# A change to a kernel

A Trainium2 kernel in raw Bass. Each change is traced through the code before it is run; then its result is given, and at the end why.

## The inputs

The reference program's inputs, by name, type and shape:

~~~text
x: float32 [4, 1024, 512]
ctx_1024: float32 [4, 1601, 512]
mask_1x1xSxS2_ik0: int32 [1, 1, 1024, 1601]
L0_attn_k: float32 [1, 2048, 512]
L0_attn_v: float32 [1, 2048, 512]
L0_attn_scale_factor: float32 [1]
L0_attn_dropout_p: float32 [1]
L0_xattn_Wq_w: float32 [512, 512]
L0_xattn_Wq_b: float32 [512]
L0_xattn_Wk_w: float32 [512, 512]
L0_xattn_Wk_b: float32 [512]
L0_xattn_Wv_w: float32 [512, 512]
L0_xattn_Wv_b: float32 [512]
L0_xattn_Wo_w: float32 [512, 512]
L0_xattn_Wo_b: float32 [512]
L0_ffn_w_shared_in: float32 [512, 1024]
L0_ffn_w_shared_out: float32 [512, 512]
L0_ffn_w1_shared: float32 [512, 1024]
L0_ffn_w2: float32 [8, 512, 512]
L0_ffn_w_gate: float32 [512, 8]
L0_ffn_gate_bias: float32 [8]
~~~

## The kernel

This version passes the check below. Parts that the changes do not touch are left out, as marked.

~~~python
import concourse.bass as bass
from concourse import mybir
from concourse.alu_op_type import AluOpType as ALU
from contextlib import ExitStack
import itertools
import numpy as np
F32 = mybir.dt.float32
F32R = mybir.dt.float32r
BF16 = mybir.dt.bfloat16
I32 = mybir.dt.int32
U32 = mybir.dt.uint32
ACT = mybir.ActivationFunctionType
# ... lines 13 to 15 left out
B, S, D = 4, 1024, 512
TOK = B * S
DC = D // P
T1 = 2048
T1C = T1 // P
# ... lines 21 to 23 left out
BANK = 512
# ... lines 25 to 33 left out
def allocator(ctx, nc, tag):
    def sb(name, shape, dt=F32):
        return ctx.enter_context(nc.sbuf_tensor(f"{tag}_{name}", shape, dt))
    def ps(name, shape, dt=F32):
        return ctx.enter_context(nc.psum_tensor(f"{tag}_{name}", shape, dt))
    def sem(name):
        return nc.alloc_semaphore(f"{tag}_{name}")
    return sb, ps, sem
def clear_semaphores(nc, earlier):
    nc.clear_and_free_semaphores(nc.allocated_since(earlier))
    nc.all_engine_barrier()
def make_identity(nc, ident, ident_b):
    with ExitStack() as ctx:
        _, _, sem = allocator(ctx, nc, "id")
        made = sem("made")
        with nc.Block() as block:
            @block.gpsimd
            def _(pool):
                pool.memset(ident[:, :], 0.0).then_inc(made, 1)
                pool.wait_ge(made, 1)
                pool.affine_select(out=ident[:, :], in_=ident[:, :], compare_op=ALU.not_equal,
                                   fill=1.0, base=0, pattern=[[-1, P]], channel_multiplier=1).then_inc(made, 1)
                pool.wait_ge(made, 2)
                pool.tensor_copy(ident_b[:, :], ident[:, :]).then_inc(made, 1)
def tokens(ap):
    return ap.rearrange("(t p) n -> t p n", p=P)
def one(ap, i):
    return ap[ds(i, 1)].squeeze(0)
def self_attention(nc, ident, x, k, v, x1, opening, weights, context):
    NB = T1 // BANK
    KB = BANK // P
    tiles = TOK // P
    SPREAD = B
    rows_of_scale = x.rearrange("b (j r) n -> b j r n", j=NB)[:, :, 0, :]
    k_t, v_t = tokens(k[0]), tokens(v[0])
    x_t, x1_t = tokens(x.rearrange("b s n -> (b s) n")), tokens(x1)
    with ExitStack() as ctx:
        sb, ps, sem = allocator(ctx, nc, "sa")
        kT = opening.keys
        vs = [sb(f"v_{part}", [P, T1C, D], F32R) for part in ("high", "low")]
        scale = sb("scale", [P, B, NB, D])
        x_norm, x_add = sb("x_norm", [P, D]), sb("x_add", [P, D])
        normed = sb("normed", [P, D])
        nT = [sb(f"nT_{part}", [P, DC, P], F32R) for part in ("high", "low")]
        scaled, prob = [opening.rows[:, n, :, :] for n in range(2)]
        pT = [sb(f"pT_{part}", [P, T1C, P], F32R) for part in ("high", "low")]
        out = sb("out", [P, D])
        stats, mean_var, var, rstd, power = sb("stats", [P, 6]), sb("mean_var", [P, 2]), sb("var", [P, 1]), sb("rstd", [P, 1]), sb("power", [P, 1])
# ... lines 82 to 88 stand in the diff
        last_ps = [scores[:, n, :].rearrange("p (c n) -> p c n", n=P) for n in range(NB)]
        nT_ps = ps("nT_ps", [P, DC, P])
# ... lines 91 to 97 stand in the diff
        weights_in, rows_in = [sem(f"weights_in{i}") for i in range(len(weights))], sem("rows_in")
        next_rows_in = sem("next_rows_in")
        last_turned, last_high, last_low = sem("last_turned"), sem("last_high"), sem("last_low")
        scale_stat, scale_root, scale_ready = sem("scale_stat"), sem("scale_root"), sem("scale_ready")
        norm_in = sem("norm_in")
        add_in = sem("add_in")
        stored = sem("stored")
        constant = sem("constant")
        stat = sem("stat")
        root = sem("root")
        normal = sem("normal")
        turned = sem("turned")
        nT_high, nT_low = sem("nT_high"), sem("nT_low")
        scored = sem("scored")
        scaled_to = sem("scaled_to")
        peak = sem("peak")
        exped = sem("exped")
        p_turned = sem("p_turned")
        pT_high, pT_low = sem("pT_high"), sem("pT_low")
        weighed = sem("weighed")
# ... lines 118 to 127 stand in the diff
            if n < GROUPS_W:
                return scale[:, n // DC, n % DC, :]
            return opening.rows[:, 0, n - GROUPS_W, :]
        def last_target(part, n):
            if n < GROUPS_W:
                return opening.weights[n // DC][part][:, :, n % DC * P:(n % DC + 1) * P]
            r = n - GROUPS_W
            return opening.cT[part][:, :, r * P:(r + 1) * P]
        with nc.Block() as block:
            @block.sync
            def _(sp):
                def load_norm(t):
                    sp.wait_ge(normal, t + 2)
                    sp.dma_start(x_norm[:, :], one(x_t, t)).then_inc(norm_in, 16)
                def load_add(t):
                    sp.wait_ge(summed, t + 2)
                    sp.dma_start(x_add[:, :], one(x_t, t)).then_inc(add_in, 16)
                def store(t):
# ... lines 146 to 172 stand in the diff
                    load_norm(t + 3)
                    load_add(t + 1)
                    store(t + 1)
                sp.wait_ge(scaled_to, NB * (tiles - S // P) + NB + 1)
                for w, weight in enumerate(weights):
                    sp.dma_start(scale[:, w, :, :], weight.rearrange("(r p) n -> p r n", p=P)).then_inc(weights_in[w], 16)
                for t in (tiles - 2, tiles - 1):
                    load_add(t)
                    if t == tiles - 1:
                        sp.wait_ge(exped, tiles + 2)
                        sp.dma_start(opening.rows[:, 0, 0:FULL, :],
                                     context[0][0:FULL * P, :].rearrange("(r p) n -> p r n", p=P)).then_inc(rows_in, 16)
                        sp.wait_ge(p_turned, NB * tiles + NB + 1)
                        sp.dma_start(opening.rows[:, 1, 0:FULL, :],
                                     context[0][FULL * P:2 * FULL * P, :].rearrange("(r p) n -> p r n", p=P)).then_inc(next_rows_in, 16)
                    store(t)
                sp.wait_ge(next_rows_in, 16)
                sp.wait_ge(stored, 16 * (tiles + 2))
            @block.gpsimd
            def _(pool):
                pool.sem_inc(root, 2)
                pool.memset(power[:, :], -0.5).then_inc(constant, 1)
                pool.wait_ge(constant, 1)
                pool.memset(scale_power[:, :], -0.5).then_inc(constant, 1)
                pool.wait_ge(constant, 2)
                def step(t):
                    pool.wait_ge(stat, t + 1)
                    pool.tensor_tensor(rstd[:, :], var[:, :], power[:, :], ALU.pow).then_inc(root, 1)
                def scale_step(b):
# ... lines 202 to 210 stand in the diff
                for b in range(1, B):
                    step(b + 1)
                    scale_step(b)
                with pool.Fori(0, tiles - B - 1) as t:
                    step(t + B + 1)
            @block.tensor
            def _(pe):
                def turn(t):
                    pe.wait_ge(normal, t + 3)
                    pe.wait_ge(nT_low, t)
                    for dc in range(DC):
                        last = pe.transpose(nT_ps[:, dc, :], normed[:, dc * P:(dc + 1) * P], ident[:, :])
                    last.then_inc(turned, 1)
                def turn_k(i):
                    wait_raw(pe, i)
                    if i >= len(k_ps):
                        pe.wait_ge(k_low, i - len(k_ps) + 1)
                    for dc in range(DC):
                        last = pe.transpose(k_ps[i % len(k_ps)][:, dc, :], raw[i % RAWS][:, dc * P:(dc + 1) * P], ident[:, :])
                    last.then_inc(k_turned, 1)
                def score(t, j):
                    if j == 0:
                        pe.wait_ge(nT_low, t + 1)
                    pe.wait_ge(scaled_to, NB * (t - 1) + j + 2 + NB)
                    for dc in range(DC):
                        last = matmul3(pe, scores[:, j, :], [n[:, dc, :] for n in nT],
                                       [kt[:, dc, j * BANK:(j + 1) * BANK] for kt in kT], dc == 0, dc == DC - 1)
                    last.then_inc(scored, 1)
                def turn_p(t, j):
                    if j == 0:
                        pe.wait_ge(exped, t + 3)
                    pe.wait_ge(pT_low, NB * t + j + 2)
                    for n in range(KB):
                        last = pe.transpose(pT_ps[j % 2][:, n, :], prob[:, j, n * P:(n + 1) * P], ident[:, :])
                    last.then_inc(p_turned, 1)
                def weigh(t, j):
                    if j == 0:
                        pe.wait_ge(summed, t + 2)
                    if isinstance(t, int) and t == 0 and j == 0:
                        wait_v_split(pe)
                    pe.wait_ge(pT_low, NB * t + j + 4)
                    for n in range(j * KB, (j + 1) * KB):
                        last = matmul3(pe, o_ps[:, :], [p[:, n, :] for p in pT], [w[:, n, :] for w in vs],
                                       n == 0, n == T1C - 1)
                    if j == NB - 1:
                        last.then_inc(weighed, 1)
                def turn_last(n):
                    if n == 0:
                        pe.wait_ge(scaled_to, NB * tiles + NB + 1)
                    if n < GROUPS_W and n % DC == 0:
                        pe.wait_ge(weights_in[n // DC], 16)
                    if n == GROUPS_W:
                        pe.wait_ge(rows_in, 16)
                    if n >= NB:
                        pe.wait_ge(last_low, n - NB + 1)
                    for dc in range(DC):
                        last = pe.transpose(last_ps[n % NB][:, dc, :], last_source(n)[:, dc * P:(dc + 1) * P], ident[:, :])
                    last.then_inc(last_turned, 1)
                def tile(t, ahead):
                    if ahead >= 1:
                        for j in range(NB - 1):
                            score(t + 1, j)
                    turn_p(t, 0)
                    turn_p(t, 1)
                    if ahead >= 1:
                        score(t + 1, NB - 1)
                    if ahead >= 2:
                        turn(t + 2)
                    for j in range(NB):
                        weigh(t, j)
                        if j + 2 < NB:
                            turn_p(t, j + 2)
                        for n in range(FULL) if ahead == 0 else ():
                            turn_last(FULL * j + n)
                    for n in range(FULL * NB, LAST_GROUPS) if ahead == 0 else ():
                        turn_last(n)
# ... lines 287 to 301 stand in the diff
                    tile(t + 1, 2)
                tile(tiles - 2, 1)
                tile(tiles - 1, 0)
            @block.scalar
            def _(act):
                def high_n(t):
                    act.wait_ge(turned, t + 3)
                    act.activation(nT[0][:, :, :], nT_ps[:, :, :], ACT.Copy).then_inc(nT_high, 1)
                def exp(t):
                    act.wait_ge(p_turned, NB * t + 1 + NB)
                    act.wait_ge(peak, t + 3)
                    act.activation(prob[:, :, :], scaled[:, :, :], ACT.Exp, bias=neg_max[:, 0:1],
                                   accum_out=total[:, 0:1]).then_inc(exped, 1)
                def high_p(t, j):
                    if j == 0:
                        act.wait_ge(weighed, t + 2)
                    act.wait_ge(p_turned, NB * t + j + 2 + NB)
                    act.activation(pT[0][:, j * KB:(j + 1) * KB, :], pT_ps[j % 2][:, :, :], ACT.Copy).then_inc(pT_high, 1)
                def high_last(n):
                    act.wait_ge(last_turned, n + 1)
                    act.activation(last_target(0, n), last_ps[n % NB], ACT.Copy).then_inc(last_high, 1)
                def tile(t, ahead):
                    high_p(t, 0)
                    high_p(t, 1)
                    if ahead >= 2:
                        high_n(t + 2)
                    for j in (2, 3):
                        high_p(t, j)
                        for n in range(FULL) if ahead == 0 else ():
                            high_last(FULL * (j - 2) + n)
                    for n in range(2 * FULL, LAST_GROUPS) if ahead == 0 else ():
                        high_last(n)
                    if ahead >= 1:
                        exp(t + 1)
                def high_k(i):
                    act.wait_ge(k_turned, i + 1)
                    act.activation(kT[0][:, :, i * P:(i + 1) * P], k_ps[i % len(k_ps)], ACT.Copy).then_inc(k_high, 1)
                def high_v(i):
                    wait_raw(act, T1C + i)
                    act.activation(vs[0][:, i, :], raw[(T1C + i) % RAWS], ACT.Copy).then_inc(v_high, 1)
                act.sem_inc(exped, 2)
                for i in range(T1C):
                    high_k(i)
                    if i == KB - 1:
# ... lines 346 to 355 stand in the diff
                tile(tiles - 1, 0)
            @block.vector
            def _(dve):
                def normalize(t):
                    dve.wait_ge(norm_in, 16 * (t + 1))
                    dve.wait_ge(root, t + 2)
                    dve.bn_stats(stats[:, :], x_norm[:, :])
                    dve.drain()
                    dve.bn_aggr(mean_var[:, :], stats[:, :])
                    dve.drain()
                    dve.tensor_scalar_add(var[:, :], mean_var[:, 1:2], EPS).then_inc(stat, 1)
                    dve.wait_ge(turned, t + 2)
                    dve.wait_ge(root, t + 3)
                    dve.tensor_scalar(normed[:, :], x_norm[:, :], mean_var[:, 0:1], rstd[:, 0:1],
                                      ALU.subtract, ALU.mult).then_inc(normal, 1)
                def low_n(t):
                    dve.wait_ge(nT_high, t + 1)
                    dve.tensor_tensor(nT[1][:, :, :], nT_ps[:, :, :], words(nT[0][:, :, :]), ALU.subtract).then_inc(nT_low, 1)
                def scale_block(t, j):
                    if j == 0:
                        dve.wait_ge(exped, t + 2)
                    dve.wait_ge(scored, NB * t + j + 1)
                    batch = scale[:, ds(t // (S // P), 1), j, :].squeeze(1)
                    if isinstance(t, int) and t == 0:
                        dve.wait_ge(scale_ready, 1)
                    dve.tensor_tensor(scaled[:, j, :], scores[:, j, :], batch, ALU.mult).then_inc(scaled_to, 1)
                def row_max(t):
                    dve.wait_ge(scaled_to, NB * (t + 1) + 1 + NB)
                    dve.tensor_reduce(neg_max[:, 0:1], scaled[:, :, :], AX.XY, ALU.max, negate=True).then_inc(peak, 1)
                def low_p(t, j):
                    dve.wait_ge(pT_high, NB * t + j + 1)
                    dve.tensor_tensor(pT[1][:, j * KB:(j + 1) * KB, :], pT_ps[j % 2][:, :, :],
                                      words(pT[0][:, j * KB:(j + 1) * KB, :]), ALU.subtract).then_inc(pT_low, 1)
                def invert(t):
                    dve.wait_ge(summed, t + 2)
                    dve.wait_ge(exped, t + 3)
                    dve.reciprocal(inv_total[:, :], total[:, :]).then_inc(inverse, 1)
                def add(t):
                    dve.wait_ge(weighed, t + 3)
                    dve.wait_ge(inverse, t + 1)
                    dve.wait_ge(add_in, 16 * (t + 1))
                    dve.wait_ge(stored, 16 * (t + 2))
                    dve.scalar_tensor_tensor(out[:, :], o_ps[:, :], inv_total[:, 0:1], x_add[:, :],
                                             ALU.mult, ALU.add).then_inc(summed, 1)
                def low_k(i):
                    dve.wait_ge(k_high, i + 1)
                    dve.tensor_tensor(kT[1][:, :, i * P:(i + 1) * P], k_ps[i % len(k_ps)],
                                      words(kT[0][:, :, i * P:(i + 1) * P]), ALU.subtract).then_inc(k_low, 1)
                def low_v(i):
                    dve.wait_ge(v_high, i + 1)
                    dve.tensor_tensor(vs[1][:, i, :], raw[(T1C + i) % RAWS], words(vs[0][:, i, :]),
                                      ALU.subtract).then_inc(v_low, 1)
                def scale_group(b, j):
                    if j == 0:
                        dve.wait_ge(scale_in[b], 16)
                    dve.bn_stats(scale_stats[:, j, :], scale[:, b, j, :])
# ... lines 412 to 418 left out
                def scale_normal(b, j):
                    dve.wait_ge(scale_root, b + 1)
                    last = dve.tensor_scalar(scale[:, b, j, :], scale[:, b, j, :], scale_mean_var[:, j, 0:1],
                                             scale_rstd[:, j:j + 1], ALU.subtract, ALU.mult)
                    if j == NB - 1:
                        last.then_inc(scale_ready, 1)
                        dve.wait_ge(scale_ready, b + 1)
                def low_last(n):
                    dve.wait_ge(last_high, n + 1)
                    dve.tensor_tensor(last_target(1, n), last_ps[n % NB], words(last_target(0, n)),
                                      ALU.subtract).then_inc(last_low, 1)
                def next_scales(t, j):
                    if isinstance(t, int) and 0 < t < B:
                        scale_normal(t, j)
                    if isinstance(t, int) and t + 1 < B:
                        scale_group(t + 1, j)
                def tile(t, ahead):
                    invert(t)
                    if ahead >= 2:
                        normalize(t + 2)
                    if ahead >= 1:
                        for j in range(NB - 1):
                            scale_block(t + 1, j)
                            next_scales(t, j)
                    low_p(t, 0)
                    low_p(t, 1)
                    if ahead >= 1:
                        scale_block(t + 1, NB - 1)
                        row_max(t + 1)
                    if ahead >= 2:
                        low_n(t + 2)
                    next_scales(t, NB - 1)
                    for j in (2, 3):
                        low_p(t, j)
                        for n in range(FULL) if ahead == 0 else ():
                            low_last(FULL * (j - 2) + n)
                    for n in range(2 * FULL, NB * FULL - FULL) if ahead == 0 else ():
                        low_last(n)
                    add(t)
                    for n in range(NB * FULL - FULL, LAST_GROUPS) if ahead == 0 else ():
                        low_last(n)
                dve.sem_inc(normal, 2)
                dve.sem_inc(scaled_to, NB + 1)
                dve.sem_inc(peak, 2)
                dve.sem_inc(pT_low, 3)
                dve.sem_inc(summed, 2)
                normalize(0)
# ... lines 466 to 491 stand in the diff
                with dve.Fori(0, tiles - 2 - B) as t:
                    tile(t + B, 2)
                tile(tiles - 2, 1)
                tile(tiles - 1, 0)
BLOCKS = 4
FULL = 3
TILES = [FULL] * (BLOCKS - 1) + [FULL + 1]
TILES_B = sum(TILES)
KEYS = [FULL * P] * (BLOCKS - 1) + [S2 - (BLOCKS - 1) * FULL * P]
MASKED = -1e9
QT = S // P
KT = (S2 + P - 1) // P
LAST = S2 - (KT - 1) * P
assert TILES_B == KT
WIDE = max(KEYS) + 1
class Opening:
    def __init__(self, nc, late, early):
        self.queries = late.enter_context(nc.sbuf_tensor("queries", [P, 2, GH, S], F32R, side="right"))
        weights = early.enter_context(nc.sbuf_tensor("weights", [P, 4, DC, D], F32R, side="right"))
        self.rows = early.enter_context(nc.sbuf_tensor("rows", [P, 2, 4, D], F32, side="right"))
        self.keys = [weights[:, :, :, :].rearrange("p w c n -> p (w c n)").rearrange("p (c n) -> p c n", n=T1),
                     self.queries[:, :, :, :].rearrange("p h j n -> p (h j n)").rearrange("p (c n) -> p c n", n=T1)]
        self.first, self.second = self.queries[:, 0, :, :], self.queries[:, 1, :, :]
        halves = self.second.rearrange("p j n -> p (j n)").rearrange("p (h c n) -> p h c n", h=2, n=D)
        self.wq = [halves[:, part, :, :] for part in range(2)]
        self.wk, self.wv = [[weights[:, 2 * w + part, :, :] for part in range(2)] for w in range(2)]
        self.weights = [self.wk, self.wv, self.wq]
        flat = self.first.rearrange("p j n -> p (j n)")
        size = DC * WIDE
        self.cT = [flat[:, part * size:(part + 1) * size].rearrange("p (c n) -> p c n", n=WIDE) for part in range(2)]
class MaskPreparation:
    ROUNDS = [(0, 8), (8, KT)]
    def __init__(self, sb, ps, sem, ident_b, mask, mask_q, mask_t, any_key):
        self.rows = mask[0, 0].rearrange("(t p) n -> t p n", p=P)
        self.ident_b, self.mask_q, self.mask_t, self.any_key = ident_b, mask_q, mask_t, any_key
        self.raw, self.zero, self.tile = sb("mk_raw", [P, S2], I32), sb("mk_zero", [P, S2], BF16), sb("mk_tile", [P, S2], BF16)
        self.none, self.some, self.weight = sb("mk_none", [P, 1]), sb("mk_some", [P, 1]), sb("mk_weight", [P, 1])
        self.some_b = sb("mk_some_b", [P, P], BF16)
        self.turned_ps, self.some_ps = ps("mk_turned_ps", [P, 8, P], BF16), ps("mk_some_ps", [P, BANK])
        self.raw_in, self.zeroed = sem("mk_raw_in"), sem("mk_zeroed")
        self.weighted, self.turned = sem("mk_weighted"), sem("mk_turned")
        self.copied, self.kept = sem("mk_copied"), sem("mk_kept")
    def load(self, sp, t):
        source = one(self.rows, t)
        sp.wait_ge(self.zeroed, t + 2)
        sp.dma_start(self.raw[:, :], source).then_inc(self.raw_in, 16)
    def vector(self, dve, t):
        dve.wait_ge(self.raw_in, 16 * (t + 1))
        dve.tensor_scalar(self.zero[:, :], self.raw[:, :], 0.0, None, ALU.is_equal).then_inc(self.zeroed, 1)
# ... lines 541 to 573 left out
def context_keys_values(nc, ident, ident_b, context, opening, bk, bv, mask, masks, kT_out, v_out, x1, q_rows):
    steps = B * BLOCKS
    wk, wv, rows = opening.wk, opening.wv, opening.rows
    with ExitStack() as ctx:
        sb, ps, sem = allocator(ctx, nc, "cxl")
# ... lines 579 to 614 left out
        def loops(eng, body):
# ... lines 616 to 620 left out
            with eng.Fori(0, B - 1) as b:
                batch(b, False)
            batch(B - 1, True)
        with nc.Block() as block:
            @block.sync
            def _(sp):
# ... lines 627 to 659 left out
                sp.wait_ge(v_stored, 16 * (TILES_B * B + 2))
# ... lines 661 to 671 left out
            def _(pe):
                def turn(b, q, r):
                    if r == 0:
                        pe.wait_ge(rows_in[q % 2], 16 * rows_arrived(b, q))
                    pe.wait_ge(cT_low, before(b, q) + max(r - 1, 0) + 3)
                    n = size(q, r)
                    for dc in range(DC):
                        last = pe.transpose(banks[:, r % 2, dc * n:(dc + 1) * n],
                                            rows[0:n, q % 2, r, dc * P:(dc + 1) * P], ident[0:n, 0:n])
                    last.then_inc(turned, 1)
                def keys(b, q, following):
                    s = BLOCKS * b + q
                    for hd in range(DC):
                        if following and hd < TILES[following[1]]:
                            turn(*following, hd)
# ... lines 687 to 722 left out
           banks[:, r % 2, 0:DC * n].rearrange("p (c n) -> p c n", c=DC), ACT.Copy).then_inc(cT_high, 1)
# ... lines 724 to 750 left out
            words(cT[q % 2][0][:, :, first:first + n]), ALU.subtract).then_inc(cT_low, 1)
                def low_k(b, q, following):
                    s = BLOCKS * b + q
                    for hd in range(DC):
                        if following and hd < TILES[following[1]]:
                            low_c(*following, hd)
                        dve.wait_ge(k_high, 4 * s + hd + 1)
                        dve.scalar_tensor_tensor(
                 kT[1][:, hd, 0:KEYS[q]], outs[:, hd, 0:KEYS[q]], k_bias[:, hd:hd + 1],
                 words(kT[0][:, hd, 0:KEYS[q]]), ALU.add, ALU.subtract).then_inc(k_low, 1)
# ... lines 761 to 770 left out
                def normalize_queries(s):
                    norm.normalize(dve, q_rows[s], q_rows[s], s).then_inc(normed, 1)
# ... lines 773 to 775 left out
                def body(b, q, following):
                    low_k(b, q, following(1))
# ... lines 778 to 785 left out
class LayerNorm:
# ... lines 787 to 807 left out
    def normalize(self, dve, out, rows, s):
        dve.wait_ge(self.root, s + 3)
        for r in range(self.R):
            last = dve.tensor_scalar(out[:, r, :], rows[:, r, :], self.mean_var[:, r, 0:1], self.rstd[:, r:r + 1],
                                     ALU.subtract, ALU.mult)
        return last
# ... lines 814 to 842 left out
def maximum_of_slot(dve, scores, mask_q, half, slot, unread, maxima):
    j_qt, kb, qt = slot // MB, slot % MB, slot // MB % QB
    return dve.tensor_tensor_reduce(
        out=unread[slot % 2][:, :], in0=scores[:, 0:MKEYS],
        in1=mask_q[:, half * QB + qt, MFIRST[kb]:MFIRST[kb] + MKEYS], scale=1.0, scalar=LOWEST,
# ... lines 848 to 857 left out
class FirstOutputs:
    def __init__(self, late, nc, first, queries_1, mask_q_flat):
        self.rows = late.enter_context(nc.sbuf_tensor("first_rows", [P, QB, D], F32, side="right"))
# ... lines 861 to 866 left out
        raw = mask_q_flat[:, :].bitcast(F32)
        raw = [raw[:, n * size:(n + 1) * size].rearrange("p (c n) -> p c n", n=D) for n in range(3)]
        self.wo_rows, self.o_in, self.next_o_in = raw
# ... lines 870 to 875 left out
def project_queries(nc, ident, x1, wq, bq, any_key, qT_out, rows, first, kT, qT, v, mask_q, row):
# ... lines 877 to 886 left out
    with ExitStack() as ctx:
        sb, ps, sem = allocator(ctx, nc, "pql")
# ... lines 889 to 899 left out
        high_n, low_n = sem("high_n"), sem("low_n")
# ... lines 901 to 907 left out
        with nc.Block() as block:
            @block.sync
            def _(sp):
# ... lines 911 to 936 left out
                for st in stored:
                    sp.wait_ge(st, 16 * 2 * B)
# ... lines 939 to 954 left out
            def _(pe):
                def turn(s, r):
                    n = R * s + r
                    if s >= 2:
                        pe.wait_ge(normal, s - 1)
                    if n >= 2:
                        pe.wait_ge(low_n, n - 1)
                    for dc in range(DC):
                        last = pe.transpose(banks[:, r % 2, dc, :], rows[s % 2][:, r, dc * P:(dc + 1) * P], ident[:, :])
                    last.then_inc(turned, 1)
# ... lines 965 to 981 left out
                for r in range(R):
                    turn(0, r)
                for s in range(steps):
                    pe.wait_ge(low_n, R * (s + 1))
                    for hd in range(DC):
# ... lines 987 to 991 left out
                        if s + 1 < steps:
                            turn(s + 1, hd)
# ... lines 994 to 999 left out
            def _(act):
                def high(s, r):
# ... lines 1002 to 1004 left out
                    act.activation(nT[s % 2][0][:, :, r * P:(r + 1) * P], banks[:, r % 2, :, :], ACT.Copy).then_inc(high_n, 1)
# ... lines 1006 to 1019 left out
            def _(dve):
# ... lines 1021 to 1023 left out
                def normalize(s):
                    norm.normalize(dve, rows[s % 2], rows[s % 2], s - 2).then_inc(normal, 1)
                def low(s, r):
                    dve.wait_ge(high_n, R * s + r + 1)
# ... lines 1028 to 1045 left out
                for s in range(steps):
                    for hd in range(DC):
# ... lines 1048 to 1056 left out
                        if hd == 2 and s + 2 < steps:
                            normalize(s + 2)
# ... lines 1059 to 1065 left out
def cross_attention(nc, ident, ident_b, kT, qT, v, mask_q, mask_t, row, oT, first, queries_1, probs, any_key, outputs, Wo, bo, x1):
    HALF = S // BANK
    units = B * GROUPS * HALF
# ... lines 1069 to 1077 left out
    SCALE = float(1.0 / np.sqrt(np.float32(DK)))
    with ExitStack() as ctx:
        sb, ps, sem = allocator(ctx, nc, "xa")
# ... lines 1081 to 1119 left out
        def wait_added(eng, u, kt, own):
# ... lines 1121 to 1124 left out
            if kt in own["dve"]:
                eng.wait_ge(dve_added, PAIRS * (DVE_ADDS * u + own["dve"].index(kt) + 1) + 1 + PAIRS * DVE_ADDS)
            else:
                eng.wait_ge(pool_added, PAIRS * (POOL_ADDS * u + max(own["pool"].index(kt), 1)) + 1 + PAIRS * POOL_ADDS)
        def loops(eng, unit):
# ... lines 1130 to 1132 left out
            with eng.Fori(0, units // (2 * HALF) - 1) as it:
                four(it * (2 * HALF), False)
            four(units - 2 * HALF, True)
        def later_loops(eng, unit, last_unit):
# ... lines 1137 to 1140 left out
            with eng.Fori(0, units // four - 1) as it:
# ... lines 1142 to 1146 left out
        with nc.Block() as block:
# ... lines 1148 to 1323 left out
            def _(act):
# ... lines 1325 to 1339 left out
                def exp(u, kt, ring, own):
                    n, keys = KT * u + kt, keys_of(kt)
                    act.wait_ge(weighed, n - RING + 2 + RING)
                    wait_added(act, u, kt - RING, own)
                    for pr in range(PAIRS):
                        act.wait_ge(scored, PAIRS * n + pr + 1)
                        act.activation(prob[ring][pr][0:keys, :, :], scores[pr][0:keys, :, :], ACT.Exp,
                                       scale=SCALE).then_inc(exped, 1)
                def unit(u, par, half, at, more):
                    for kt in range(KT):
                        if kt + 1 < KT:
                            exp(u, kt + 1, (at + kt + 1) % RING, OWN if more else OWN_LAST)
                        elif more:
                            exp(u + 1, 0, (at + KT) % RING, OWN)
# ... lines 1354 to 1368 left out
                exp(0, 0, 0, OWN)
# ... lines 1370 to 1487 left out
class TileTables:
# ... lines 1489 to 1501 left out
    def fill(self, nc, dve, h, next_row, first_row):
# ... lines 1503 to 1517 left out
        source = self.whole
        for n in range(3):
            skip, target = 1 << n, ends[n % 2]
            dve.tensor_copy(target[:, 0:skip], source[:, 0:skip])
            dve.tensor_tensor(target[:, skip:E], source[:, skip:E], source[:, 0:E - skip], ALU.add)
            dve.drain()
            source = target
        dve.tensor_tensor(self.shift[:, :], source[:, :], self.whole[:, :], ALU.subtract)
        dve.tensor_scalar(self.step[:, :], self.whole[:, :], -float(P), float(REGION[h]), ALU.mult, ALU.add)
        dve.tensor_tensor(past, number.unsqueeze(2).broadcast_to(shape), each_tile(source[:, :]), ALU.is_ge)
# ... lines 1528 to 1548 left out
def hidden_layers(nc, ident, oT, outputs, x1, w_in, w_gate, gate_bias, x2, hT, sorted_in, plan, w_out, ws):
# ... lines 1550 to 1557 left out
    with ExitStack() as keep:
# ... lines 1559 to 1572 left out
        with ExitStack() as ctx:
# ... lines 1574 to 1583 left out
            raw = [g_raw[:, :, :], raw_t, two_chunks(hidden[:, :, :]), two_chunks(rows2[:, :, :]), raw_t]
            raw += [late_raw[:, :, :]] * DC
# ... lines 1586 to 1596 left out
            before, ones_b, behind = sb("before", [P, P], BF16), sb("ones_b", [P, P], BF16), sb("behind", [P, 1])
# ... lines 1598 to 1611 left out
            high_n, low_n = sem("high_n"), sem("low_n")
# ... lines 1613 to 1627 left out
            with nc.Block() as block:
                @block.sync
                def _(sp):
# ... lines 1631 to 1661 left out
                    def load_piece(n):
# ... lines 1663 to 1666 left out
                        sp.dma_start(raw[n], pieces[n][0]).then_inc(w_loaded[n], 16)
# ... lines 1668 to 1728 left out
                def _(pe):
# ... lines 1730 to 1737 left out
                    def turn(s, r):
                        pe.wait_ge(normal, s + 3)
                        if s:
                            pe.wait_ge(low_n, R * s + r + 2)
                        for dc in range(DC):
                            last = pe.transpose(turned_of(s, r)[:, dc, :], rows2[:, r, dc * P:(dc + 1) * P], ident[:, :])
                        last.then_inc(turned, 1)
# ... lines 1745 to 1778 left out
                    def body(s, half, more):
                        for r in range(R) if more else ():
                            project(s + 1, r)
                            if s == 0 and r == 1:
                                for turn_r in range(R):
                                    turn(0, turn_r)
# ... lines 1785 to 1791 left out
                        for n in range(R, NH):
                            if more:
                                turn(s + 1, n - R)
# ... lines 1795 to 1800 left out
                def _(act):
# ... lines 1802 to 1805 left out
                    def split_n(s, half, r):
                        act.wait_ge(turned, R * s + r + 1)
                        act.activation(nT[half][0][:, :, r * P:(r + 1) * P], turned_of(s, r), ACT.Copy).then_inc(high_n, 1)
                    def high_piece(n):
                        act.wait_ge(w_loaded[n], 16)
                        act.activation(pieces[n][1], raw[n], ACT.Copy).then_inc(w_high, 1)
# ... lines 1812 to 1843 left out
                def _(dve):
# ... lines 1845 to 1859 left out
                    def normalize(s):
                        if s:
                            dve.wait_ge(turned, R * s)
                        norm.normalize(dve, rows2, rows, s).then_inc(normal, 1)
                    def low_piece(n):
                        dve.wait_ge(w_high, n + 1)
                        dve.tensor_tensor(pieces[n][2], raw[n], words(pieces[n][1]), ALU.subtract).then_inc(w_low, 1)
                    def start():
                        statistics(0)
                        normalize(0)
# ... lines 1870 to 1885 left out
                        normalize(1)
                        low_piece(4)
                    def split_n(s, half, r):
                        dve.wait_ge(high_n, R * s + r + 1)
# ... lines 1890 to 1955 left out
                    def body(s, half, more):
                        if s == 0:
                            start()
                        elif more:
# ... lines 1960 to 1962 left out
                            normalize(s + 1)
# ... lines 1964 to 1993 left out
def experts(nc, ident, hT, x2, shared, sorted_in, sorted_out, ws, w2, plan, y):
    tiles = TOK // P
    FIRST = PART_TILES[0]
# ... lines 1997 to 2004 left out
    with ExitStack() as ctx:
        sb, ps, sem = allocator(ctx, nc, "ex")
# ... lines 2007 to 2031 left out
        def through(eng, first, count, body):
            whole = count // RING
            with eng.Fori(0, whole) as n:
# ... lines 2035 to 2044 left out
        with nc.Block() as block:
            @block.sync
            def _(sp):
# ... lines 2048 to 2059 left out
                def load_sum(t):
# ... lines 2061 to 2064 left out
                    source = shared_t if t < FIRST else x_t
                    sp.dma_start(sums[t % SUMS], one(source, t)).then_inc(sum_in[t % SUMS], 16)
# ... lines 2067 to 2079 left out
                through(sp, ROUTED, ROUTED_TILES[0], lambda i, slot, turn: load_routed(0, i, slot))
# ... lines 2081 to 2119 left out
            def _(pe):
                def turn_rows(g, slot, turn):
                    pe.wait_ge(src_in[slot], 16 * (turn + 1))
# ... lines 2123 to 2139 left out
                def routed(part, count):
                    first = STARTS[part]
                    def body(i, slot, turn):
                        turn_rows(first + i + 1, (slot + 1) % RING, turn + (slot + 1) // RING)
# ... lines 2144 to 2164 left out
            def _(act):
# ... lines 2166 to 2181 left out
                def keep(part, i, slot, turn):
                    n = STARTS[part] - ROUTED + i
                    place = one(tokens(sorted_out[part]), i)
                    act.wait_ge(rows_out[slot], 16 * (turn - ROUTED // RING + 1))
# ... lines 2186 to 2189 left out
                def routed(part, count):
                    def body(i, slot, turn):
                        high_routed(STARTS[part] - ROUTED + i + 1, (slot + 1) % RING)
                        keep(part, i, slot, turn)
# ... lines 2194 to 2213 left out
            def _(dve):
# ... lines 2215 to 2256 left out
                through(dve, ROUTED, ROUTED_TILES[0], lambda i, slot, turn: low_routed(ROUTED + i, slot))
# ... lines 2258 to 2271 left out
def decoder_layer(nc, x, context, mask, k, v, Wq, bq, Wk, bk, Wv, bv, Wo, bo, w_shared_in, w_shared_out, w1, w2,
# ... lines 2273 to 2276 left out
    kT = [dram(f"kT_{part}", [B, D, S2]) for part in ("high", "low")]
    qT = [dram(f"qT_{part}", [B, D, S]) for part in ("high", "low")]
    values = dram("values", [B, GROUPS, S2, P])
    row = dram("row", [H, P])
    oT = dram("oT", [B * GROUPS, P, S])
# ... lines 2282 to 2286 left out
    with ExitStack() as ctx:
# ... lines 2288 to 2296 left out
        with ExitStack() as masks:
            mask_q_flat = masks.enter_context(nc.sbuf_tensor("mask_q", [P, QT * S2], BF16))
# ... lines 2299 to 2326 left out
def kernel(**inputs):
# ... lines 2328 to 2338 left out
    return result.results[0]["out_y"].reshape(B, S, D)
~~~

## The check

Each version is built for the chip and then run in the instruction-level simulator with its race detector on. The run must end, and the outputs must be finite and agree with the reference within bounds. A version can fail by a data race, a semaphore race, a deadlock, NaN or inf, wrong values, a read of memory that it has not written, or a refusal by the build. The simulator fills memory that was never written with NaN and refuses most reads of bytes that still belong to an earlier tile. The race detector takes semaphore waits and drains, with what follows from them, as order. Queue order serves between TensorE's matmuls and transposes, except in the row-tile case below; on another engine it does not order a compute instruction's write after an earlier compute instruction's read, whatever the distance. It also counts as data races, when nothing orders them, two engines on one PSUM bank and 32-partition quadrant, reads included; two matmuls from different row tiles of one tiling mode into one bank and quadrant; and two Pool instructions in which different Q7 cores both read or both write the same 16 partitions, the cores being counted from each operand's start partition. A wait on an engine's compute instruction covers its earlier compute instructions. Most reads of SBUF or PSUM bytes last written under another tensor's name are refused, padding included.

## Change 1, to the kernel above

~~~diff
--- before.py
+++ after.py
@@ -82,7 +82,11 @@
         neg_max, total, inv_total = sb("neg_max", [P, 1]), sb("total", [P, 1]), sb("inv_total", [P, 1])
         spare = sb("spare", [P, D])
         raw = [prob[:, j, :] for j in range(NB)] + [out[:, :], x_add[:, :], spare[:, :]]
+        raw += [scale[:, b, j, :] for b in range(B - 1, 0, -1) for j in range(NB)]
         RAWS = len(raw)
+        ARRIVALS = 10
+        POOL_V = T1C // 2
+        IN_PROB, IN_SCALE = RAWS + NB - T1C, RAWS - T1C
         scale_stats, scale_mean_var = sb("scale_stats", [P, NB, 6]), sb("scale_mean_var", [P, NB, 2])
         scale_var, scale_rstd, scale_power = sb("scale_var", [P, NB]), sb("scale_rstd", [P, NB]), sb("scale_power", [P, NB])
         scores = ps("scores", [P, NB, BANK])
@@ -91,7 +95,7 @@
         pT_ps = [ps(f"pT_ps{i}", [P, KB, P]) for i in range(2)]
         o_ps = ps("o_ps", [P, D])
         k_ps = [pT_ps[0][:, :, :], pT_ps[1][:, :, :], o_ps[:, :].rearrange("p (c n) -> p c n", n=P)]
-        raw_in = [sem(f"raw_in{i}") for i in range(RAWS)]
+        raw_in = [sem(f"raw_in{i}") for i in range(ARRIVALS)]
         k_turned, k_high, k_low = sem("k_turned"), sem("k_high"), sem("k_low")
         v_high, v_low, v_low_pool = sem("v_high"), sem("v_low"), sem("v_low_pool")
         scale_in = [sem(f"scale_in{b}") for b in range(B)]
@@ -118,10 +122,10 @@
         inverse = sem("inverse")
         summed = sem("summed")
         def wait_raw(eng, m):
-            eng.wait_ge(raw_in[m % RAWS], 16 * (m // RAWS + 1))
+            eng.wait_ge(raw_in[m % ARRIVALS], 16 * (m // ARRIVALS + 1))
         def wait_v_split(eng):
-            eng.wait_ge(v_low, T1C // 2)
-            eng.wait_ge(v_low_pool, T1C // 2)
+            eng.wait_ge(v_low_pool, POOL_V)
+            eng.wait_ge(v_low, T1C - POOL_V)
         GROUPS_W = len(weights) * DC
         LAST_GROUPS = GROUPS_W + FULL
         def last_source(n):
@@ -146,27 +150,30 @@
                     sp.wait_ge(summed, t + 3)
                     sp.dma_start(one(x1_t, t), out[:, :]).then_inc(stored, 16)
                 def load_raw(m):
-                    gone = m - RAWS
+                    gone = m - ARRIVALS
                     if 0 <= gone < T1C:
                         sp.wait_ge(k_turned, gone + 1)
                     elif gone >= T1C:
-                        sp.wait_ge(v_low_pool if gone % 2 else v_low, (gone - T1C) // 2 + 1)
+                        sp.wait_ge(v_high, gone - T1C + 1)
                     source = one(k_t, m) if m < T1C else one(v_t, m - T1C)
-                    sp.dma_start(raw[m % RAWS], source).then_inc(raw_in[m % RAWS], 16)
+                    sp.dma_start(raw[m % RAWS], source).then_inc(raw_in[m % ARRIVALS], 16)
                 def load_scale(b):
                     sp.dma_start(scale[:, b, :, :], rows_of_scale[b].partition_broadcast(P)).then_inc(scale_in[b], 16)
                 sp.sem_inc(stored, 32)
                 load_norm(0)
                 for m in range(2 * T1C):
                     load_raw(m)
-                    if m == KB - 1:
+                    if m == T1C - 1:
                         load_scale(0)
                     if m == 2 * KB:
                         load_norm(1)
                 load_norm(2)
-                for b in range(1, B):
+                sp.wait_ge(k_turned, T1C)
+                sp.wait_ge(v_low_pool, IN_SCALE)
+                load_scale(1)
+                wait_v_split(sp)
+                for b in range(2, B):
                     load_scale(b)
-                wait_v_split(sp)
                 load_add(0)
                 store(0)
                 with sp.Fori(0, tiles - 3) as t:
@@ -202,9 +209,10 @@
                     pool.wait_ge(scale_stat, b + 1)
                     pool.tensor_tensor(scale_rstd[:, :], scale_var[:, :], scale_power[:, :], ALU.pow).then_inc(scale_root, 1)
                 step(0)
-                scale_step(0)
                 step(1)
-                for i in range(1, T1C, 2):
+                for i in range(POOL_V):
+                    if i == 2:
+                        scale_step(0)
                     pool.wait_ge(v_high, i + 1)
                     pool.tensor_tensor(vs[1][:, i, :], raw[(T1C + i) % RAWS], words(vs[0][:, i, :]),
                                        ALU.subtract).then_inc(v_low_pool, 1)
@@ -287,15 +295,14 @@
                 pe.sem_inc(turned, 2)
                 pe.sem_inc(p_turned, NB + 1)
                 pe.sem_inc(weighed, 2)
-                for i in range(3 * KB):
+                for i in range(KB):
                     turn_k(i)
-                    if i == KB - 1:
-                        turn(0)
+                turn(0)
                 for j in range(NB):
+                    for i in range((j + 1) * KB, min(j + 2, NB) * KB):
+                        turn_k(i)
                     pe.wait_ge(k_low, KB * (j + 1))
                     score(0, j)
-                    for i in range(3 * KB, 4 * KB) if j == 0 else ():
-                        turn_k(i)
                 turn(1)
                 tile(0, 2)
                 with pe.Fori(0, tiles - 3) as t:
@@ -346,10 +353,11 @@
                         high_n(0)
                 for i in range(T1C):
                     high_v(i)
+                    if i == POOL_V:
+                        high_n(1)
                     if i == T1C - 3:
-                        high_n(1)
-                wait_v_split(act)
-                exp(0)
+                        act.wait_ge(v_low_pool, IN_PROB)
+                        exp(0)
                 with act.Fori(0, tiles - 2) as t:
                     tile(t, 2)
                 tile(tiles - 2, 1)
@@ -466,26 +474,18 @@
                 for i in range(KB):
                     low_k(i)
                 low_n(0)
+                for i in range(KB, T1C):
+                    low_k(i)
+                normalize(1)
                 for j in range(NB):
                     scale_group(0, j)
-                for i in range(KB, 3 * KB):
-                    low_k(i)
                 for j in range(NB):
                     scale_normal(0, j)
-                scale_block(0, 0)
-                for i in range(3 * KB, 4 * KB):
-                    low_k(i)
-                normalize(1)
-                scale_block(0, 1)
-                for i in (0, 2, 4):
-                    low_v(i)
-                scale_block(0, 2)
-                for i in (6, 8, 10):
-                    low_v(i)
-                scale_block(0, 3)
+                for j in range(NB):
+                    scale_block(0, j)
                 low_n(1)
                 row_max(0)
-                for i in (12, 14):
+                for i in range(POOL_V, T1C):
                     low_v(i)
                 for t in range(B):
                     tile(t, 2)
~~~

### Trace

1. The diff, hunk by hunk.
- Buffers: `raw` gains twelve `scale` blocks (b = 3, 2, 1, four j each). RAWS = 4+3+12 = 19, ARRIVALS = 10, POOL_V = 8, IN_PROB = 19+4-16 = 7, IN_SCALE = 3.
- `raw_in` becomes ten semaphores; `wait_raw` uses modulo 10; `wait_v_split` asks for 8 on each semaphore.
- SP: `load_raw` throttles by ten; `load_scale(0)` moves to m = 15; `load_scale(1)` gets two waits; `load_scale(2)` and `load_scale(3)` follow `wait_v_split`.
- Pool: lows for V 0..7, with `scale_step(0)` at i = 2.
- PE: K turns are interleaved with `score(0, j)`.
- ACT: `high_n(1)` after `high_v(8)`; `exp(0)` after `high_v(13)`, behind `v_low_pool` 7.
- DVE: `low_k` 4..15, `normalize(1)`, scale work for batch 0, four blocks, `low_n(1)`, `row_max(0)`, then V 8..15.

2. Slots. K m = 0..15: 0..3 prob, 4 out, 5 x_add, 6 spare, 7..10 scale[3], 11..14 scale[2], 15 scale[1] j=0. V 0..2 (m = 16..18) take scale[1] j = 1..3. V 3..6 (m = 19..22) take prob, V7 out, V8 x_add, V9 spare, V 10..13 scale[3], V14 and V15 scale[2] j = 0, 1. So only m = 19..31 overwrite a slot, each one K tile m-19.

3. Is a K tile overwritten before its transpose? At m = 19, gone = 9 and `sp.wait_ge(k_turned, gone + 1)` asks 10, while only K0 is lost. At m = 25 the wait is 16, so every K tile has been read. For m = 26..31 the wait is `v_high` 1..6, and K 7..12 are already covered by that 16. PE had waited for each K tile's arrival, so the earlier DMA write is ordered as well.

4. Can one `raw_in` count two DMAs in flight? The Trainium skill's DMA page warns that increments of two transfers sharing a semaphore can mix. DMA m+10 is issued only after `k_turned` m+1, or `v_high` m-15. Both follow the reader's own wait for m: PE's `wait_raw(pe, i)` or ACT's `wait_raw(act, T1C + i)`. For m = 21, m+10 = 31 waits `v_high` 6, which is V5, m = 21. One transfer per semaphore is therefore in flight, and m = 31 asks raw_in[1] for 64, its fourth use. The counts match.

5. `load_scale(1)` overwrites K15 and V 0..2. Its waits are `k_turned` 16 and `v_low_pool` 3. Pool's low i waits `v_high` i+1, so the third Pool low also stands for ACT's three reads. All four blocks are covered. `load_scale(2)` and `load_scale(3)` cover V 10..15 and K 7..14: `wait_v_split` needs Pool 0..7 and DVE 8..15, and K was settled at m = 25. `load_add(0)` writes x_add (V8) behind the same wait.

6. Does `exp(0)` write prob while V 3..6 are still read? `act.wait_ge(v_low_pool, IN_PROB)` asks 7, which is Pool lows 0..6, ending exactly at V6. ACT's own earlier reads of these slots are not ordered by its queue, but Pool waited `v_high` 7, so that wait returns through them. K 0..3 were turned before m = 19..22 were issued. No gap remains here.

7. `out` holds V7 and is next written by DVE's `add(0)`, behind `weighed` 3. PE's `weigh(0, 0)` calls `wait_v_split(pe)`, so Pool's low 7 has ended. Spare has no later writer.

8. Does PE start? turn_k 0..3 needs `k_low` 1 for i = 3. `turn(0)` needs `normal` 3 from DVE's first work. Turns 4..7 need `k_low` up to 5, past DVE's `low_n(0)`, which needs ACT's `high_n(0)` after `high_k(3)`; that needs `turned` 3, already issued. j = 1 turns 8..11, j = 2 turns 12..15, j = 3 has range(16, 16). `score(0, j)` asks `scaled_to` j+2, at most 5, and DVE's `sem_inc(scaled_to, NB + 1)` gives 5. PE therefore reaches `turn(1)` without any scale block.

9. DVE after `low_k(15)`: `normalize(1)` needs `norm_in` 32 (loaded at m = 8 behind `normal` 3), root 3, then `turned` 3 and root 4. Pool's `step(1)` now precedes both its V loop and `scale_step(0)`, so root 4 arrives. normed is rewritten only after `turn(0)`; var is rewritten after root 3, which is Pool's read of it. mean_var is rewritten after the drain that follows `bn_stats`. `turn(1)` then gets `normal` 4.

10. Is there a cycle through `scale_step(0)`? Pool stops at i = 2 on `scale_stat` 1. DVE supplies it after `scale_group(0, j)`, which needs `scale_in[0]`; SP issues that at m = 15, behind `k_turned` 6. DVE needs nothing from Pool's lows there. DVE's `scale_normal` needs `scale_root` 1, the very step Pool then runs. The interior of `scale_group` after `bn_stats` is left out; it is unchanged, and the root wait stands between the statistics and the in-place normalization. `scale_ready` 1 orders the blocks after it.

11. ACT: `high_v(8)` needs m = 24, behind `k_turned` 15. `high_n(1)` needs `turned` 4, from step 8 and step 9. That count follows all `score(0, j)` on PE, so rewriting nT[0] is ordered after its readers; `low_n(1)` inherits that through `nT_high` 2. `exp(0)` needs `peak` 3, and `row_max(0)` precedes every `low_v` on DVE, so it does not wait for `high_v(14)`, which follows `exp(0)`. Then `low_v(14)` and `low_v(15)` receive theirs. SP at m = 31 needs only `v_high` 6. No wait circles back.

12. First trip of tile(0). PE `score(1, 0)` needs `nT_low` 2 and `scaled_to` 6, both before DVE's V lows. `turn_p(0, 0)` needs exped 3 and reuses a `k_ps` bank, already released by `k_low` 16. `weigh(0, 0)` overwrites o_ps, the third `k_ps`, under the same release. DVE's `scale_group(1, j)` needs `load_scale(1)`, which SP reaches after `load_norm(2)` (`normal` 4). `normalize(2)` needs that `norm_in` 48. All are issued before SP's `wait_v_split`, itself met before DVE's tile(0).

13. PSUM sharing between engines: each `k_ps` bank goes PE, ACT, DVE through `k_turned`, `k_high`, `k_low`, and turn i waits `k_low` i-2. nT_ps has the same chain. Scores bank j is read after `scored` and rewritten only after `scaled_to`. The PSUM page of the Trainium skill makes simultaneous access to one bank and quadrant an error; none is left unordered here.

14. Operands: the new `raw` entries are [P, D] fp32 in SBUF from partition 0, legal for PE transpose, ACT copy and Pool subtract, and each is written by DMA under the name `scale` before its read. No space is added, and semaphores are fewer than nineteen slots would have asked.

15. Weighing: no fault was followed to a failure. The riskiest access is `exp(0)` over prob while V tiles pass through it, closed by `act.wait_ge(v_low_pool, IN_PROB)` with 7; next is `load_scale(1)` over V 0..2, closed by 3. The unseen part of `scale_group` is the main remaining doubt. The forecast is that the version will pass.

Verdict before the run: it passes the check (chance of passing: 90 in 100).

### Result

The version passed the check. It also gave the right result on a Trainium2 chip.

## Why change 1 passed

A near version deadlocked:

~~~text
DeadlockException: Deadlock detected!
simulate(): machine quiescent with 28 timeline(s) still parked — deadlock:
  core 0 I-1047: parked on SemWait { wait: SyncWait { sync_type: semaphore, id: 153, ant_name: Some("sa_turned"), wait_mode: sem_ge_imm, wait_value: Some(4), wait_reg: None }, receive_overhead_ns: 8 }
  core 0 I-1220: parked on SemWait { wait: SyncWait { sync_type: semaphore, id: 151, ant_name: Some("sa_root"), wait_mode: sem_ge_imm, wait_value: Some(4), wait_reg: None }, receive_overhead_ns: 7 }
[cut]
~~~

From that version to this one:

~~~diff
--- before.py
+++ after.py
@@ -210,7 +210,8 @@
                     pool.tensor_tensor(scale_rstd[:, :], scale_var[:, :], scale_power[:, :], ALU.pow).then_inc(scale_root, 1)
                 step(0)
-                scale_step(0)
                 step(1)
                 for i in range(POOL_V):
+                    if i == 2:
+                        scale_step(0)
                     pool.wait_ge(v_high, i + 1)
                     pool.tensor_tensor(vs[1][:, i, :], raw[(T1C + i) % RAWS], words(vs[0][:, i, :]),
~~~

The easiest break was Pool's order. DVE now runs `normalize(1)` before `scale_group(0, j)`. With t = 1 its last wait, `dve.wait_ge(root, t + 3)`, asks 4: two from `pool.sem_inc(root, 2)`, one each from `step(0)` and `step(1)`.

`scale_step(0)` waits `scale_stat` 1, which DVE can give only after `normalize(1)`. The line that keeps this right is `if i == 2:`: `scale_step(0)` follows `step(1)`, so root reaches 4 first. Pool's lows 0 and 1, standing before it, need only `v_high` 1 and 2, and ACT gives those without `scale_root`.

The near version had `scale_step(0)` before `step(1)`. Pool waited for DVE's scale statistics while DVE waited for root 4. I-1220, parked on `sa_root` 4, is likely that wait in `normalize(1)`. I-1047, on `sa_turned` 4, is likely ACT's `high_n(1)`, since `turn(1)` needs `normal` 4. Pool's own parked wait is not among the printed lines. The rule comes from the code: each engine runs its waits in program order, so a wait must not stand ahead of the increment its own producer needs.

The trace in hindsight. The forecast was right. Steps 9 and 10 decided it: they name the moved `step(1)`, root 4 and the `scale_stat` wait, which is the near version's cycle.

Step 12 is false in "itself met before DVE's tile(0)". `wait_v_split` also asks `v_low_pool` 8. DVE's `low_v(14)` follows ACT's `exp(0)`, which guarantees only 7; Pool's eighth low is not ordered before DVE's `tile(0)`. This is harmless, since that low waits only for `v_high` 8.

Step 10 left the interior of `scale_group` open; the pass settles it for the check, and the right result on the chip agrees.

To carry over. When work is reordered on one engine, recheck the wait order on the engine that exchanges semaphores with it. Here, moving DVE's `normalize(1)` ahead of the scale statistics required Pool's `step(1)` ahead of `scale_step(0)`.
